# A change to a kernel

A Trainium2 kernel in raw Bass. Each change is traced through the code before it is run; then its result is given, and at the end why.

## The inputs

From the reference program:

~~~python
kernel_name = 'mk_gnn_preln_d1_gnn_r8_5a7bb6'
~~~

The reference program's inputs, by name, type and shape:

~~~text
x: float32 [12500, 16]
src: int32 [400000]
dst: int32 [400000]
edge_attr_8: float32 [400000, 8]
L0_gnn_edge_w: float32 [3, 8, 256]
L0_gnn_edge_b: float32 [3, 256]
L0_gnn_root_w: float32 [3, 16, 16]
L0_gnn_root_b: float32 [3, 16]
L0_gnn_bn_gamma: float32 [2, 16]
L0_gnn_bn_beta: float32 [2, 16]
L0_gnn_pred_w: float32 [16, 16]
L0_gnn_pred_b: float32 [16]
~~~

## The kernel

This version passes the check below. Parts that the changes do not touch are left out, as marked.

~~~python
from contextlib import ExitStack
import concourse.bass as bass
from concourse import mybir
P = 128
ALU = mybir.AluOpType
ACT = mybir.ActivationFunctionType
AX_X = mybir.AxisListType.X
F32 = mybir.dt.float32
F32R = mybir.dt.float32r
I16 = mybir.dt.int16
I32 = mybir.dt.int32
U8 = mybir.dt.uint8
TILES = 25
RUN = 5
BLOCKS = TILES // RUN
PICKS = (10, 10, 11)
MOST = max(PICKS)
FOLD = 4
FINE = 28
ROWS = 448
PASSES = 2 * FOLD - 1
BANKS = 4
SLOTS = 5
PAIR = 2
GANG = 4
SPAN = 100
SHIFTS = 4
QUAD = 4
HALF = MOST - 5
KEYS = 3
TURNS = 3
BREATH = 7
TRIPLE = 3
WIN = 32
FAR_WIN = 112
NODE_P = 125
ROOM = 4
SUB = 4
EPS = 1e-5
CREDIT = SLOTS
def gnn_kernel(nc, x, src, dst, edge_attr, edge_w, edge_b, root_w, root_b, gamma, beta, pred_w, pred_b, out):
    N, D = x.shape
    E, F = edge_attr.shape
    L = edge_w.shape[0]
    FD = F * D
    GE = P * TILES
    G = E // GE
    BODIES = G // SLOTS
    PER = N // NODE_P
    CHUNKS = PER // SUB
    CN = NODE_P * SUB
    NB = G * BLOCKS
    R = -(-NB // GANG)
    QROUNDS = QUAD * BLOCKS // GANG
    FAR = -(-N // FAR_WIN)
    assert E == G * GE and G == BODIES * SLOTS and FD == P and D * (F + 1) <= 512
    assert GANG * WIN == P and QROUNDS * SPAN <= 512 and NB == BLOCKS * G
    assert N == NODE_P * PER and PER == CHUNKS * SUB and CHUNKS % SLOTS == 0 and CN <= 512
    SELW = FINE * D
    HALF_P = P // 2
    PLACES = FINE * ROWS
    assert SELW <= 512 and PLACES >= N and 2 * ROWS == PASSES * P
    table = nc.dram_tensor("node_table", [PLACES, D], F32, kind="Internal").ap()
    keys = nc.dram_tensor("edge_keys", [G, MOST * P], I16, kind="Internal").ap()
    def picks(g):
        return PICKS[g % len(PICKS)]
    def fetches(g):
        return TILES - picks(g)
    def first_pick(g):
        return MOST - picks(g)
    def parts(g):
        return slice(first_pick(g), HALF), slice(HALF, MOST)
    def total(of, k):
        return k // G * sum(map(of, range(G))) + sum(map(of, range(k % G)))
    def picks_before(k):
        return total(picks, k)
    def blocks_of(a, tail=""):
        return a.rearrange(f"(n p j) {tail} -> n p j {tail}", p=P, j=RUN)
    src_b, dst_b, ea_b = blocks_of(src), blocks_of(dst), blocks_of(edge_attr, "f")
    with ExitStack() as ctx:
        def sb(name, shape, dt=F32):
            return ctx.enter_context(nc.sbuf_tensor(name, shape, dt))
        def ps(name, shape):
            return ctx.enter_context(nc.psum_tensor(name, shape, F32))
        def sem(name):
            return ctx.enter_context(nc.semaphore(name))
        idx = [sb(f"idx{u}", [P, TILES - min(PICKS)], I32) for u in range(SLOTS)]
        ea = [sb(f"ea{u}", [P, TILES, F]) for u in range(SLOTS)]
        WIDTH = D + FD
# ... lines 90 to 94 left out
        x_far = xbig[:, 0:RUN * WIDTH].rearrange("p (a b) -> p a b", b=WIDTH)
        hot = [sb("hot0", [P, TILES, WIN])]
        hot += [rows_room[:, i * TILES * WIN:(i + 1) * TILES * WIN].rearrange("p (t w) -> p t w", w=WIN)
                for i in range(TRIPLE - 1)]
        h_room = sb("h_room", [P, ROOM * SUB * NODE_P])
# ... lines 100 to 106 left out
        fine = sb("fine", [P, G, MOST], U8)
        mask = [sb(f"mask{i}", [P, MOST, FINE], U8) for i in range(PAIR)]
        spread = sb("spread", [P, HALF, D, FINE])
        nodes = sb("nodes", [P, PASSES, D, FINE], F32R)
        pad = sb("pad", [PLACES - N, D])
        NODES = FOLD * SELW
# ... lines 113 to 117 left out
        slide = sb("slide", [P, R])
        merge = [sb(f"merge{i}", [P, SPAN]) for i in range(SHIFTS)]
        far_i = sb("far_i", [P, 1], I32)
        KEYED = MOST * P
        USED = max(PER * D, NODES)
        assert G <= P and KEYED <= HALF * SELW and PER * D <= HALF * SELW
        key16 = key_all[0:G, KEYS - 1, :, :]
        fine_f = spread[0:G, :, :, :].rearrange("p a b c -> p (a b c)")[:, 0:KEYED].rearrange("g (t p) -> g t p", p=P)
        low_at = max(USED + NB * RUN, 2 * NODES)
        src_at = low_at + 3 * R * GANG
        SOURCES = (BLOCKS - BLOCKS // 2) * RUN * P
        assert N + WIN < 1 << 15 and src_at + SOURCES + KEYED <= TRIPLE * TILES * WIDTH
        src_rows = xbig[0:G, src_at:src_at + SOURCES].bitcast(I32)
        by_tile = src_rows.rearrange("g (a p j) -> g a j p", a=SOURCES // (RUN * P), j=RUN)
# ... lines 132 to 160 left out
        eps = sb("eps", [P, 1])
        z = [sb(f"z{i}", [P, D + FD]) for i in range(PAIR)]
        zT = sb("zT", [P, QROUNDS, SPAN])
        zxT = sb("zxT", [D, QROUNDS, SPAN])
        low_c = sb("low_c", [G, BLOCKS])
        ones = sb("ones", [P, P])
        far_p = sb("far_p", [P, 1])
        far_a = sb("far_a", [P, 1])
        ln_m = sb("ln_m", [NODE_P, PER])
        ln_v = sb("ln_v", [NODE_P, PER])
        ln_r = sb("ln_r", [NODE_P, PER])
        bn_s = spread[0:D, :, :, :].rearrange("p a b c -> p (a b c)")[:, 0:CHUNKS * 6].rearrange("d (c s) -> d c s", s=6)
        bn_m = sb("bn_m", [D, 2])
        bn_d = sb("bn_d", [D, 1])
        bn_r = sb("bn_r", [D, 1])
        bn_a = sb("bn_a", [D, 1])
        bn_t = sb("bn_t", [D, 1])
        bn_b = sb("bn_b", [D, 1])
        bn_diag = sb("bn_diag", [D, 2 * D])
        far_idx, far_ea, far_rel = (
            distance[i][:].rearrange("p a b -> p (a b)").bitcast(dt)[:, 0:n]
            for i, dt, n in ((0, I32, RUN), (1, F32, RUN * F), (2, F32, RUN)))
        far_ea = far_ea.rearrange("p (j f) -> p j f", f=F)
        far_hot = spread[:].rearrange("p a b c -> p (a b c)")[:, 0:RUN * FAR_WIN].rearrange("p (j w) -> p j w", w=FAR_WIN)
        far_z = z[0][0:FAR_WIN, :]
        far_zT = zT[:].rearrange("p q w -> p (q w)")[:, 0:FAR_WIN]
        far_zxT = zxT[:].rearrange("p q w -> p (q w)")[:, 0:FAR_WIN]
        far_col = sb("far_col", [P, 1])
        far_col_i = sb("far_col_i", [P, 1], I32)
        bank = [ps(f"bank{i}", [P, 512]) for i in range(8)]
        QUADS = -(-G // QUAD)
        p_z = [bank[i][:, 0:D + FD] for i in range(PAIR)]
        p_zT, p_zxT = bank[2][:, 0:SPAN], bank[2][0:D, SPAN:2 * SPAN]
        p_agg = [bank[2][q % GANG * WIN:q % GANG * WIN + D, q // GANG * SPAN:(q // GANG + 1) * SPAN]
                 for q in range(QROUNDS)]
        p_far, p_far_agg = bank[0][0:FAR_WIN, 0:D + FD], bank[1][0:D, 0:FAR_WIN]
        p_farT, p_farxT = bank[2][:, 0:FAR_WIN], bank[2][0:D, FAR_WIN:2 * FAR_WIN]
        p_sel = [bank[3 + i][:, 0:SELW] for i in range(BANKS)]
        p_t = [bank[i][0:NODE_P, 0:SUB * D].rearrange("p (m d) -> p m d", d=D) for i in range(TURNS)]
        WIDE = TILES * F
        assert PAIR * WIDE + FAR_WIN <= 512
        p_ea = [bank[7][:, i * WIDE:(i + 1) * WIDE].rearrange("p (j f) -> p j f", f=F) for i in range(PAIR)]
        p_col = bank[7][:, PAIR * WIDE:PAIR * WIDE + FAR_WIN]
        p_norm = bank[6][0:NODE_P, 0:2 * D]
        p_r = [bank[i][0:D, 0:CN].rearrange("d (m p) -> d m p", m=SUB) for i in range(TURNS, 2 * TURNS)]
        p_root = [bank[TURNS + i // GANG][i % GANG * WIN:i % GANG * WIN + D, 0:CN].rearrange("d (m p) -> d m p", m=SUB)
                  for i in range(2 * GANG)]
        s_const = sem("const_loaded")
        s_dst = sem("dst_loaded")
        s_iota = sem("iota_done")
        s_v = sem("vector_step")
        s_base = sem("base_step")
        s_baseT = sem("base_step_of_tensor")
        s_flag = sem("flag_ready")
        s_ident = sem("ident_ready")
        s_var = sem("variance_ready")
        s_std = sem("std_ready")
        s_rows = sem("rows_ready")
        s_table = sem("table_written")
        s_w = sem("weights_set")
        s_stats = sem("chunk_stats")
        s_bn = sem("norm_ready")
        s_first = sem("chunk_in_agg")
        s_stage = sem("chunk_staged")
# ... lines 225 to 246 left out
        s_low = sem("low_onehot_ready")
        s_pick = sem("tile_picked")
        s_taken = sem("pick_taken")
        s_mask = sem("masks_ready")
# ... lines 251 to 257 left out
        s_merge = sem("merge_onehot_ready")
        s_z = sem("round_copied")
        s_T = sem("sums_transposed")
        s_zT = sem("transposed_copied")
        s_mm = sem("messages_ready")
        s_add = sem("messages_added")
        s_x = sem("x_loaded")
        s_out = sem("output_written")
# ... lines 266 to 279 left out
        def chunk_of(c):
            return agg[:, 0:N].rearrange("d (p m) -> d m p", m=PER)[:, bass.ds(c * SUB, SUB), :]
        def run_of(c):
            return agg[:, c * CN:(c + 1) * CN].rearrange("d (m p) -> d m p", m=SUB)
        def bodies(eng):
            for b in range(BODIES):
                yield b, b == 0, b == BODIES - 1
        def node_chunks(eng, n0):
            for c in range(CHUNKS):
                yield c, c % SLOTS, n0 + c
        def rounds_done(g):
            return R if g == G - 1 else BLOCKS * (g + 1) // GANG
        def rounds_of(g):
            return range(rounds_done(g - 1) if g else 0, rounds_done(g))
        def stepped(k):
            return k // G * R + rounds_done(k % G)
        def summed(k):
            return k // G * R + -(-(k % G + 1) * BLOCKS // GANG)
        def quad_rounds(q):
            return range(q * QROUNDS, min((q + 1) * QROUNDS, R))
        def landed(eng, layer, g):
            done = sum(fetches(i) for i in range(g % SLOTS, g + 1, SLOTS))
            every = sum(fetches(i) for i in range(g % SLOTS, G, SLOTS))
            eng.wait_ge(s_gath[g % SLOTS], (layer * every + done) * 16)
        def ends_quad(g):
            return g % QUAD == QUAD - 1 or g == G - 1
        def apart(eng):
            eng.sem_inc(s_mark, 1)
        def farthest(eng):
            eng.wait_ge(s_flag, 1)
            return eng.value_load(far_i[0:1, 0:1], min_val=0, max_val=N + WIN)
        @block.sync
        def _(sp):
# ... lines 313 to 321 left out
            def write_table(layer):
                sp.wait_ge(s_rows, layer + 1)
                sp.dma_start(table[0:N, :].rearrange("(p m) d -> p m d", m=PER), rows).then_inc(s_table, 16)
                sp.wait_ge(s_table, layer * 16 + 16)
                sp.wait_ge(s_padw, 16)
                by_row = table.rearrange("(r f) d -> r (f d)", f=FINE)
                whole = (FOLD - 1) * P
                sp.dma_start(nodes_raw[:, 0:FOLD - 1, :, :].rearrange("p k f d -> p k (f d)"),
                             by_row[0:whole, :].rearrange("(k p) x -> p k x", p=P)).then_inc(s_nload, 16)
                for i in range(2):
                    sp.dma_start(nodes_raw[i * HALF_P:(i + 1) * HALF_P, FOLD - 1, :, :].rearrange("p f d -> p (f d)"),
                                 by_row[whole:ROWS, :]).then_inc(s_nload, 16)
            def load_far(layer):
                with sp.Fori(0, NB) as n:
                    sp.wait_ge(s_fgo, layer * NB + n + 1)
                    sp.dma_start(far_idx, src_b[bass.ds(n, 1), :, :].rearrange("n p j -> (n p) j")).then_inc(s_fload, 16)
                    sp.dma_start(far_ea, ea_b[bass.ds(n, 1), :, :, :].rearrange("n p j f -> (n p) j f")
                                 ).then_inc(s_fload, 16)
            def load_edges(layer, b, u):
                sp.wait_ge(s_prod, layer * G + b * SLOTS + (u + 1))
                n = (b * SLOTS + u) * BLOCKS
                blocks = (TILES - min(PICKS)) // RUN
                sp.dma_start(idx[u][:].rearrange("p (a j) -> p a j", j=RUN),
                             src_b[n:n + blocks, :, :].rearrange("a p j -> p a j")).then_inc(s_idx[u], 16)
                sp.dma_start(ea[u][:].rearrange("p (a j) f -> p a (j f)", j=RUN),
                             ea_b[n:n + BLOCKS, :, :, :].rearrange("a p j f -> p a (j f)")).then_inc(s_idx[u], 16)
            def load_keys(layer, b, u):
                sp.wait_ge(s_keyd, 16)
                sp.wait_ge(s_low, (layer * G + b * SLOTS) * 2 + (2 * u + 2 * CREDIT - 2))
                g = b * SLOTS + u
                sp.dma_start(key[u % KEYS][:, first_pick(g):MOST, :].rearrange("p t e -> p (t e)"),
                             keys[g:g + 1, first_pick(g) * P:MOST * P].to_broadcast([P, picks(g) * P])).then_inc(s_key[u], 16)
            AHEAD = 2
            def load_others(layer):
                for u in range(AHEAD, SLOTS):
                    load_keys(layer, 0, u)
                for b in range(1, BODIES):
                    for u in range(SLOTS):
                        load_edges(layer, b, u)
                        load_keys(layer, b, u)
                far = farthest(sp)
                with sp.If(far > WIN - 1):
                    load_far(layer)
                sp.sem_inc(s_mark, 1)
# ... lines 366 to 388 left out
        def _(pool):
# ... lines 390 to 393 left out
            def gather_far(layer):
                with pool.Fori(0, NB) as n:
                    pool.wait_ge(s_fload, (layer * NB + n) * 32 + 32)
                    apart(pool)
                    for j in range(RUN):
                        pool.indirect_dma_start(
                            out=x_far[:, j, 0:D], out_offset=None, in_=table[:, :],
                            in_offset=bass.IndirectOffsetOnAxis(ap=far_idx[:, j:j + 1], axis=0),
                        ).then_inc(s_fgath, 16)
            def gather(layer):
                pool.wait_ge(s_table, layer * 16 + 16)
                apart(pool)
                for b in range(BODIES):
                    for u in range(SLOTS):
# ... lines 408 to 412 left out
                        for j in range(fetches(b * SLOTS + u)):
                            if j == BREATH and b * SLOTS + u:
                                landed(pool, layer, b * SLOTS + u - 1)
                            pool.indirect_dma_start(
# ... lines 417 to 419 left out
                far = farthest(pool)
                with pool.If(far > WIN - 1):
                    gather_far(layer)
                pool.sem_inc(s_mark, 1)
# ... lines 424 to 426 left out
        def _(dve):
            steps = [0]
            def step(ins):
                steps[0] += 1
                ins.then_inc(s_v, 1)
                dve.wait_ge(s_v, steps[0])
# ... lines 433 to 471 left out
            def cells(of, tiles, j):
                return of[:, tiles, :].rearrange("g (a j) p -> g a j p", j=j)
# ... lines 474 to 488 left out
            for c in range(-(-MOST // GANG)):
                some = min(GANG, MOST - c * GANG)
                dve.wait_ge(s_fineT, c + 1)
                nc.vector.tensor_copy(fine[:, :, c * GANG:c * GANG + some].rearrange("p g t -> p t g"),
                                      bank[c][:, 0:some * G].rearrange("p (t g) -> p t g", g=G)).then_inc(s_fine, 1)
            dve.wait_ge(s_dst, 32)
            step(nc.vector.tensor_copy(dst_at, dst_at.bitcast(I32)))
# ... lines 496 to 528 left out
            def set_weights(layer):
                nc.vector.tensor_copy(w_now[:], w_all[:, bass.ds(layer, 1), :].rearrange("p l o -> p (l o)"))
                nc.vector.tensor_copy(eb_now[:], eb_all[:, bass.ds(layer, 1), :].rearrange("p l o -> p (l o)"))
                nc.vector.tensor_copy(rw_now[:], rw_all[:, bass.ds(layer, 1), :].rearrange("p l o -> p (l o)")
                                      ).then_inc(s_w, 1)
            def root_sums(layer):
                for c, u, n in node_chunks(dve, layer * 2 * CHUNKS):
                    dve.wait_ge(s_root, n + (1 + CREDIT))
                    nc.vector.tensor_scalar(run_of(c), p_root[c % len(p_root)], rb_all[:, bass.ds(layer, 1)], None,
                                            ALU.add).then_inc(s_node, 1)
                dve.wait_ge(s_node, (layer * 2 + 1) * CHUNKS + CREDIT)
                apart(dve)
            def segments_far(layer):
                with dve.Fori(0, NB) as n:
# ... lines 543 to 545 left out
                    nc.vector.tensor_scalar(far_rel, dst_rel[:, bass.ds(n, 1), :].rearrange("p n j -> p (n j)"),
                                            float(FAR_WIN - WIN), None, ALU.add).then_inc(s_fv, 1)
                    nc.vector.tensor_scalar(far_col[:], base_f[:, bass.ds(n, 1)], float(WIN - FAR_WIN), None,
                                            ALU.add).then_inc(s_fv, 1)
                    dve.wait_ge(s_fload, m0 * 32 + 32)
# ... lines 551 to 569 left out
            def onehots(buf, rel):
                _, tiles, wide = buf.shape
                return nc.vector.tensor_tensor(
                    buf, p_col[:, 0:wide].unsqueeze(1).to_broadcast([P, tiles, wide]),
                    rel.unsqueeze(2).to_broadcast([P, tiles, wide]), ALU.is_equal)
            def products(buf, rows_of, features):
                tiles = buf.shape[1]
                xj = rows_of.unsqueeze(2).to_broadcast([P, tiles, F, D])
                ef = features.unsqueeze(3).to_broadcast([P, tiles, F, D])
                return nc.vector.tensor_tensor(
                    buf[:, :, D:D + FD].rearrange("p j (f d) -> p j f d", d=D), xj, ef, ALU.mult)
            def split_nodes(layer):
                dve.wait_ge(s_keyd, 16)
# ... lines 583 to 594 left out
            def compare_targets(layer, b, u):
                k = layer * G + b * SLOTS + u
                if k >= TRIPLE:
                    dve.wait_ge(s_round, summed(k - TRIPLE))
                n = (b * SLOTS + u) * BLOCKS
                onehots(hot[(b * SLOTS + u) % TRIPLE][:], dst_rel[:, n:n + BLOCKS, :].rearrange("p n j -> p (n j)")).then_inc(s_hot, 1)
            def set_masks(layer, b, u):
                k = layer * G + b * SLOTS + u
                g = b * SLOTS + u
                here = slice(first_pick(g), MOST)
                n = picks(g)
                if k > 1:
                    dve.wait_ge(s_taken, picks_before(k - 1))
                nc.vector.tensor_tensor(
                    mask[k % PAIR][:, here, :], p_col[:, 0:FINE].unsqueeze(1).to_broadcast([P, n, FINE]),
                    fine[:, g, here].unsqueeze(2).to_broadcast([P, n, FINE]),
                    ALU.is_equal).then_inc(s_mask, 1)
            def take_picks(layer, b, u, half):
                k = layer * G + b * SLOTS + u
                part = parts(k % G)[half]
                t0, t1 = part.start, part.stop
                before = picks_before(k)
                dve.wait_ge(s_mask, k + 1)
                dve.wait_ge(s_xg, k * 2 + half)
                for t in range(t0, t1):
                    n = before + t - first_pick(k % G)
                    dve.wait_ge(s_pick, n + 1)
                    nc.vector.tensor_tensor(
                        spread[:, t - t0, :, :],
                        mask[k % PAIR][:, t, :].unsqueeze(1).to_broadcast([P, D, FINE]),
                        p_sel[n % BANKS].rearrange("p (d f) -> p d f", d=D), ALU.mult).then_inc(s_taken, 1)
                dve.wait_ge(s_taken, n + 1)
                nc.vector.tensor_reduce(xg[u % SLOTS][:, TILES - MOST + t0:TILES - MOST + t1, :],
                                        spread[:, 0:t1 - t0, :, :], AX_X, ALU.add).then_inc(s_xg, 1)
            def multiply_picked(layer, b, u):
                k = layer * G + b * SLOTS + u
                dve.wait_ge(s_ea, k + 1)
                dve.wait_ge(s_xg, k * 2 + 2)
                if k >= TRIPLE:
                    dve.wait_ge(s_round, summed(k - TRIPLE))
                taken = slice(fetches(k % G), TILES)
                products(xw[k % TRIPLE][:, taken, :], xg[u][:, taken, :], p_ea[k % PAIR][:, taken, :])
            def multiply_fetched(layer, b, u):
                k = layer * G + b * SLOTS + u
                landed(dve, layer, b * SLOTS + u)
                here = slice(0, fetches(k % G))
                products(xw[k % TRIPLE][:, here, :], xg[u][:, here, :],
                         p_ea[k % PAIR][:, here, :]).then_inc(s_prod, 1)
            def set_merges(layer, g):
                for r in rounds_of(g):
                    n = layer * R + r
                    if n >= SHIFTS:
                        dve.wait_ge(s_T, n - SHIFTS + 1)
                    nc.vector.tensor_scalar(merge[r % SHIFTS][:], p_col[:, 0:SPAN], slide[:, r:r + 1], None,
                                            ALU.is_equal).then_inc(s_merge, 1)
            def read_bases(rounds):
                return [dve.value_load(base_i[0:1, r:r + 1], min_val=0, max_val=N - 1) for r in rounds]
            def add_quad(layer, q, bases):
                rounds = quad_rounds(q)
                dve.wait_ge(s_mm, layer * QUADS + q + 1)
                for r, base in zip(rounds, bases):
                    here = agg[:, bass.ds(base, SPAN)]
                    dve.wait_ge(s_add, layer * R + r + CREDIT)
                    nc.vector.tensor_tensor(here, here, p_agg[r % QROUNDS], ALU.add).then_inc(s_add, 1)
            def copy_features(layer, b, u):
                body = layer * BODIES + b + u // SLOTS
                k = layer * G + b * SLOTS + u
                u = u % SLOTS
                dve.wait_ge(s_idx[u], body * 32 + 32)
                dve.wait_ge(s_prod, k + CREDIT - 1)
                nc.vector.tensor_copy(p_ea[k % PAIR], ea[u][:]).then_inc(s_ea, 1)
            def segments(layer):
                copy_features(layer, 0, 0)
# ... lines 668 to 671 left out
                for b, first, last in bodies(dve):
                    for u in range(SLOTS):
                        another = not (last and u == SLOTS - 1)
                        g = b * SLOTS + u
                        ended = quad_rounds((g - 1) // QUAD) if g and ends_quad(g - 1) else range(0)
                        under_picked = (len(ended) + 1) // 2
                        multiply_picked(layer, b, u)
                        bases = read_bases(ended[:under_picked])
                        multiply_fetched(layer, b, u)
                        bases += read_bases(ended[under_picked:])
                        set_merges(layer, g)
                        if another:
# ... lines 684 to 686 left out
                            take_picks(layer, b, u + 1, 1)
                        if not (last and u >= SLOTS - 2):
                            set_masks(layer, b, u + 2)
                        if g and ends_quad(g - 1):
                            add_quad(layer, (g - 1) // QUAD, bases)
                add_quad(layer, QUADS - 1, read_bases(quad_rounds(QUADS - 1)))
                dve.wait_ge(s_add, layer * R + (R + CREDIT))
                apart(dve)
                far = farthest(dve)
                with dve.If(far > WIN - 1):
                    segments_far(layer)
                dve.sem_inc(s_mark, 1)
# ... lines 699 to 704 left out
            BN_STEPS = 6
            for layer in range(L - 1):
                segments(layer)
                taken = [0]
                def link(ins):
                    taken[0] += 1
                    ins.then_inc(s_v, 1)
                    dve.wait_ge(s_v, layer * BN_STEPS + (steps[0] + taken[0]))
# ... lines 713 to 729 left out
                dve.wait_ge(s_norm, layer + 1)
                dve.wait_ge(s_node, (layer * 2 + 2) * CHUNKS + CREDIT)
                apart(dve)
                scale, shift = (p_norm[:, i * D:(i + 1) * D].unsqueeze(1).to_broadcast([NODE_P, PER, D])
                                for i in range(2))
                link(nc.vector.tensor_tensor(rows, rows, scale, ALU.mult))
                link(nc.vector.tensor_tensor(rows, rows, shift, ALU.add))
                assert taken[0] == BN_STEPS
                nc.vector.tensor_scalar(rows, rows, 0.0, None, ALU.max).then_inc(s_rows, 1)
                compare_targets(layer + 1, 0, 0)
# ... lines 740 to 744 left out
            for c, u, n in node_chunks(dve, (2 * L - 1) * CHUNKS):
                dve.wait_ge(s_root, n + (1 + CREDIT))
                nc.vector.tensor_tensor(rows[:, bass.ds(c * SUB, SUB), :], p_t[u % TURNS],
                                        x_nm[:, bass.ds(c * SUB, SUB), :], ALU.add).then_inc(s_node, 1)
            dve.wait_ge(s_node, 2 * L * CHUNKS + CREDIT)
            nc.vector.tensor_tensor(rows, rows, pb[:].unsqueeze(1).to_broadcast([NODE_P, PER, D]),
                                    ALU.add).then_inc(s_rows, 1)
        @block.scalar
        def _(act):
            act.dma_start(src_rows, src.rearrange("(g e) -> g e", g=G)[:, GE - SOURCES:GE]).then_inc(s_src, 16)
            act.wait_ge(s_var, 1)
            nc.scalar.activation(ln_v[:], ln_v[:], ACT.Sqrt, bias=eps[0:NODE_P, :], scale=1.0 / D).then_inc(s_std, 1)
            act.dma_start(dst_at.bitcast(I32)[:, NB // 2:NB, :],
                          dst_b[NB // 2:NB, :, :].rearrange("n p j -> p n j")).then_inc(s_dst, 16)
            act.wait_ge(s_rows, 1)
            for cb in range(CHUNKS // SLOTS):
                if cb == 1:
                    act.wait_ge(s_key16, 1)
                    act.dma_start(keys, key16.rearrange("g t p -> g (t p)")).then_inc(s_keyd, 16)
                for u in range(SLOTS):
                    c = cb * SLOTS + u
                    nc.scalar.activation(stage[u], rows[:, bass.ds(c * SUB, SUB), :], ACT.Copy).then_inc(s_stage, 1)
                for u in range(SLOTS):
                    c = cb * SLOTS + u
                    act.wait_ge(s_chT, cb * SLOTS + (u + 1))
                    nc.scalar.activation(chunk_of(c), p_r[u % TURNS], ACT.Copy).then_inc(s_first, 1)
            act.wait_ge(s_first, CHUNKS)
            def normed(number, function=ACT.Relu, chunk=run_of, **norm):
                for c, u, n in node_chunks(act, number * CHUNKS):
                    act.wait_ge(s_root, n + 1)
                    nc.scalar.activation(hT[u][:], chunk(c), function, **norm).then_inc(s_hT, 1)
            normed(0)
            def copy_rounds(layer, g):
                for r in rounds_of(g):
                    n = layer * R + r
                    act.wait_ge(s_round, n + 1)
                    if n >= PAIR:
                        act.wait_ge(s_T, n - PAIR + 1)
                    nc.scalar.activation(z[r % PAIR][:], p_z[r % PAIR], ACT.Copy).then_inc(s_z, 1)
            def copy_transposed(layer, g):
                for r in rounds_of(g):
                    if r % QROUNDS == 0 and layer + r:
                        act.wait_ge(s_mm, layer * QUADS + r // QROUNDS)
                    act.wait_ge(s_T, layer * R + r + 1)
                    nc.scalar.activation(zT[:, r % QROUNDS, :], p_zT, ACT.Copy)
                    nc.scalar.activation(zxT[:, r % QROUNDS, :], p_zxT, ACT.Copy).then_inc(s_zT, 1)
            def copy_segments_far(layer):
                with act.Fori(0, NB) as n:
                    with act.Fori(0, FAR) as w:
                        m = (layer * NB + n) * FAR + w
                        act.wait_ge(s_fseg, m + 1)
                        nc.scalar.activation(far_z, p_far, ACT.Copy).then_inc(s_fz, 1)
                        act.wait_ge(s_fT, m + 1)
                        nc.scalar.activation(far_zT, p_farT, ACT.Copy)
                        nc.scalar.activation(far_zxT, p_farxT, ACT.Copy).then_inc(s_fzT, 1)
            def compare_keys(layer, b, u, half, between=None):
                body = layer * BODIES + b + u // SLOTS
                k = layer * G + b * SLOTS + u
                u = u % SLOTS
                tiles = parts(k % G)[half]
                act.wait_ge(s_key[u], body * 16 + 16)
                if k:
                    act.wait_ge(s_pick, picks_before(k - 1) + parts((k - 1) % G)[half].stop - first_pick((k - 1) % G))
                before = k * (4 * FOLD) + half * 2 * FOLD
                act.wait_ge(s_dist, before + 1)
                for f in range(FOLD):
                    nc.scalar.activation(distance[f][:, 0:tiles.stop - tiles.start, :], key[u % KEYS][:, tiles, :], ACT.Abs,
                                         bias=low_id[:, f:f + 1]).then_inc(s_dist, 1)
                if between is not None:
                    copy_rounds(layer, between)
                for f in range(FOLD):
                    act.wait_ge(s_dist, before + f + 2)
                    nc.scalar.activation(low_hot[:, f, tiles, :], distance[f][:, 0:tiles.stop - tiles.start, :], ACT.Relu,
                                                bias=one[:], scale=-1.0).then_inc(s_dist, 1)
                act.wait_ge(s_dist, before + 2 * FOLD + 1)
                act.sem_inc(s_low, 1)
            def copy_picked_rows(layer, b, u):
                k = layer * G + b * SLOTS + u
                act.wait_ge(s_xg, k * 2 + 2)
                if k >= TRIPLE:
                    act.wait_ge(s_round, summed(k - TRIPLE))
                taken = slice(fetches(k % G), TILES)
                nc.scalar.activation(xw[k % TRIPLE][:, taken, 0:D], xg[u][:, taken, :], ACT.Copy).then_inc(s_xc, 1)
            def copy_fetched_rows(layer, b, u):
                k = layer * G + b * SLOTS + u
                landed(act, layer, b * SLOTS + u)
                here = slice(0, fetches(k % G))
                nc.scalar.activation(xw[k % TRIPLE][:, here, 0:D], xg[u][:, here, :], ACT.Copy).then_inc(s_xc, 1)
            def copy_segments(layer):
                for u, half in ((0, 0), (0, 1), (1, 0), (1, 1)):
                    compare_keys(layer, 0, u, half)
                for b, first, last in bodies(act):
                    for u in range(SLOTS):
                        g = b * SLOTS + u
                        copy_picked_rows(layer, b, u)
                        copy_fetched_rows(layer, b, u)
                        if g:
                            copy_transposed(layer, g - 1)
                        if not (last and u >= SLOTS - 2):
                            compare_keys(layer, b, u + 2, 0)
                            compare_keys(layer, b, u + 2, 1, between=g)
                        else:
                            copy_rounds(layer, g)
                copy_transposed(layer, G - 1)
                far = farthest(act)
                with act.If(far > WIN - 1):
                    copy_segments_far(layer)
                act.sem_inc(s_mark, 1)
            for layer in range(L - 1):
                copy_segments(layer)
                for c, u, n in node_chunks(act, (layer * 2 + 1) * CHUNKS):
                    act.wait_ge(s_root, n + (1 + CREDIT))
                    nc.scalar.activation(rows[:, bass.ds(c * SUB, SUB), :], p_t[u % TURNS], ACT.Copy).then_inc(s_node, 1)
                act.wait_ge(s_var, layer + 2)
                nc.scalar.activation(bn_d[:], bn_m[:, 1:2], ACT.Sqrt, bias=eps[0:D, :]).then_inc(s_std, 1)
                act.wait_ge(s_bn, layer + 1)
                normed(layer * 2 + 2, bias=bn_b[:], scale=bn_a[:])
            copy_segments(L - 1)
            act.wait_ge(s_bn, L)
            normed(2 * L - 1, chunk=chunk_of)
        @block.tensor
        def _(pe):
            for _ in range(CREDIT):
                pe.sem_inc(s_root, 1)
            pe.wait_ge(s_ident, 1)
            pe.wait_ge(s_finef, 1)
            for c in range(-(-MOST // GANG)):
                for t in range(c * GANG, min(c * GANG + GANG, MOST)):
                    last = nc.tensor.transpose(bank[c][:, t % GANG * G:(t % GANG + 1) * G], fine_f[:, t, :], ident[0:G, 0:G])
                last.then_inc(s_fineT, 1)
            def find_bases():
                pe.wait_ge(s_fine, -(-MOST // GANG))
                pe.wait_ge(s_base, 1)
                for c in range(BLOCKS):
                    to = bank[0][0:G, c * P:(c + 1) * P] if c < GANG else bank[2][0:G, 0:P]
                    last = nc.tensor.transpose(to, low_p[:, c * G:(c + 1) * G], ident[:])
                last.then_inc(s_baseT, 1)
                pe.wait_ge(s_base, 2)
                nc.tensor.matmul(bank[1][:, 0:GANG * G], ones[0:G, :], low_d[:, 0:GANG * G], start=True, stop=True)
                nc.tensor.matmul(bank[2][:, P:P + G], ones[0:G, :], low_d[:, GANG * G:NB], start=True,
                                 stop=True).then_inc(s_baseT, 1)
                pe.wait_ge(s_base, 3)
                nc.tensor.transpose(bank[0][0:1, 0:P], far_p[:], ident[:]).then_inc(s_baseT, 1)
            for cb in range(CHUNKS // SLOTS):
                if cb == CHUNKS // SLOTS - 2:
                    find_bases()
                for u in range(SLOTS):
# ... lines 892 to 894 left out
                    for m in range(SUB):
                        last = nc.tensor.transpose(p_r[u % TURNS][:, m, :], stage[u][:, m, :],
                                                   ident[0:NODE_P, 0:NODE_P])
                    last.then_inc(s_chT, 1)
            pe.wait_ge(s_first, CHUNKS)
            def root_products(layer):
                pe.wait_ge(s_w, layer + 1)
                apart(pe)
                for c, u, n in node_chunks(pe, layer * 2 * CHUNKS):
                    pe.wait_ge(s_hT, layer * CHUNKS + c + 1)
                    pe.wait_ge(s_node, max(n - len(p_root) + 1, n - c) + CREDIT)
                    nc.tensor.matmul(p_root[c % len(p_root)], rw_now[:], hT[u][:], start=True, stop=True).then_inc(s_root, 1)
            root_products(0)
            def sum_round(layer, r):
                n = layer * R + r
                if n >= PAIR:
                    pe.wait_ge(s_z, n - PAIR + 1)
                blocks = range(r * GANG, min((r + 1) * GANG, NB))
                for j in range(RUN):
                    for at in blocks:
                        g, t, c = at // BLOCKS, at % BLOCKS * RUN + j, at % GANG
                        done = nc.tensor.matmul(p_z[r % PAIR][c * WIN:(c + 1) * WIN, :], hot[g % TRIPLE][:, t, :],
                                                xw[(layer * G + g) % TRIPLE][:, t, :], start=j == 0, stop=j == RUN - 1)
                done.then_inc(s_round, 1)
            def segment_sums_far(layer):
                with pe.Fori(0, NB) as n:
                    pe.wait_ge(s_fprod, layer * NB + n + 1)
                    apart(pe)
                    with pe.Fori(0, FAR) as w:
                        m = (layer * NB + n) * FAR + w
                        pe.wait_ge(s_fhot, m + 1)
                        for j in range(RUN):
                            last = nc.tensor.matmul(p_far, far_hot[:, j, :], x_far[:, j, :], start=j == 0,
                                                    stop=j == RUN - 1)
                        last.then_inc(s_fseg, 1)
                        pe.wait_ge(s_fz, m + 1)
                        nc.tensor.transpose(p_farT, far_z[:, D:D + FD], ident[0:FAR_WIN, 0:FAR_WIN])
                        nc.tensor.transpose(p_farxT, far_z[:, 0:D], ident[0:FAR_WIN, 0:FAR_WIN]).then_inc(s_fT, 1)
                        pe.wait_ge(s_fzT, m + 1)
                        nc.tensor.matmul(p_far_agg, w_now[:], far_zT, start=True, stop=False)
                        nc.tensor.matmul(p_far_agg, eb_now[:], far_zxT, start=False, stop=True).then_inc(s_fmm, 1)
            def pick(layer, b, u, t):
                k = layer * G + b * SLOTS + u
                for half, tiles in enumerate(parts(k % G)):
                    if t == tiles.start:
                        pe.wait_ge(s_low, k * 2 + (half + 1 + 2 * CREDIT))
                place_in_all = picks_before(k) + t - first_pick(k % G)
                if place_in_all >= BANKS:
                    pe.wait_ge(s_taken, place_in_all - BANKS + 1)
                for i in range(PASSES):
                    last = nc.tensor.matmul(
                        p_sel[place_in_all % BANKS], low_hot[:, i // 2, t, :],
                        nodes[:, i, :, :].rearrange("p d f -> p (d f)"), start=i == 0, stop=i == PASSES - 1)
                last.then_inc(s_pick, 1)
            def transpose_round(layer, r):
                n = layer * R + r
                pe.wait_ge(s_z, n + 1)
                pe.wait_ge(s_merge, n + 1)
                if n:
                    pe.wait_ge(s_zT, n)
                pe.wait_ge(s_add, layer * R + r - r % QROUNDS + CREDIT)
                nc.tensor.matmul(p_zT, z[r % PAIR][:, D:D + FD], merge[r % SHIFTS][:], start=True, stop=True)
                nc.tensor.matmul(p_zxT, z[r % PAIR][:, 0:D], merge[r % SHIFTS][:], start=True, stop=True).then_inc(s_T, 1)
            def messages_of(layer, q):
                rounds = quad_rounds(q)
                count = len(rounds)
                pe.wait_ge(s_zT, layer * R + rounds[-1] + 1)
                for first in range(0, count, GANG):
                    some = range(first, min(first + GANG, count))
                    for q in some:
                        nc.tensor.matmul(p_agg[q], w_now[:], zT[:, q, :], start=True, stop=False)
                    for q in some:
                        last = nc.tensor.matmul(p_agg[q], eb_now[:], zxT[:, q, :], start=False, stop=True)
                last.then_inc(s_mm, 1)
            def segment_sums(layer):
                pe.wait_ge(s_nodes, layer + 1)
                apart(pe)
                pe.wait_ge(s_node, (layer * 2 + 1) * CHUNKS + CREDIT)
                apart(pe)
                for t in range(first_pick(0), MOST):
                    pick(layer, 0, 0, t)
                for b, first, last in bodies(pe):
                    for u in range(SLOTS):
                        g = b * SLOTS + u
                        k = layer * G + g
                        ended = list(rounds_of(g - 1)) if g else []
                        for t in range(MOST):
                            if not (last and u == SLOTS - 1) and t >= first_pick(g + 1):
                                pick(layer, b, u + 1, t)
                            if t in (1, 3) and t // 2 < len(ended):
                                transpose_round(layer, ended[t // 2])
                            if t == 7 and ended and ends_quad(g - 1):
                                messages_of(layer, (g - 1) // QUAD)
                        pe.wait_ge(s_hot, k + 1)
                        pe.wait_ge(s_xc, 2 * k + 2)
                        pe.wait_ge(s_prod, k + (1 + CREDIT))
                        for r in rounds_of(g):
                            sum_round(layer, r)
                for r in rounds_of(G - 1):
                    transpose_round(layer, r)
                messages_of(layer, QUADS - 1)
                far = farthest(pe)
                with pe.If(far > WIN - 1):
                    segment_sums_far(layer)
                pe.sem_inc(s_mark, 1)
            for layer in range(L - 1):
                segment_sums(layer)
                pe.wait_ge(s_sum, layer + 1)
                for c, u, n in node_chunks(pe, (layer * 2 + 1) * CHUNKS):
                    pe.wait_ge(s_node, n + (CREDIT - 1))
                    apart(pe)
                    for m in range(SUB):
                        last = nc.tensor.transpose(p_t[u % TURNS][:, m, :], chunk_of(c)[:, m, :], ident[0:D, 0:D])
                    last.then_inc(s_root, 1)
                pe.wait_ge(s_diag, layer + 1)
                apart(pe)
                nc.tensor.matmul(p_norm, ones[0:D, 0:NODE_P], bn_diag[:], start=True, stop=True).then_inc(s_norm, 1)
                root_products(layer + 1)
            segment_sums(L - 1)
            for c, u, n in node_chunks(pe, (2 * L - 1) * CHUNKS):
                pe.wait_ge(s_hT, L * CHUNKS + c + 1)
                pe.wait_ge(s_node, n + (CREDIT - 1))
                apart(pe)
                for m in range(SUB):
                    last = nc.tensor.matmul(p_t[u % TURNS][:, m, :], hT[u][:, m, :], pw[:], start=True, stop=True)
                last.then_inc(s_root, 1)
def kernel(**inputs):
    import numpy as _np
    import concourse.bacc as _bacc
    from concourse import mybir as _mybir
# ... lines 1025 to 1034 left out
    for name, a in laid.items():
        a = _np.ascontiguousarray(a)
        arrays[f"in_{name}"] = a
        args.append(nc.dram_tensor(f"in_{name}", a.shape, _mybir.dt.from_np(a.dtype), kind="ExternalInput").ap())
    o = nc.dram_tensor("out_x", w["x"].shape, _mybir.dt.float32, kind="ExternalOutput").ap()
# ... lines 1040 to 1043 left out
~~~

## The check

Each version is built for the chip and then run in the instruction-level simulator with its race detector on. The run must end, and the outputs must be finite and agree with the reference within bounds. A version can fail by a data race, a semaphore race, a deadlock, NaN or inf, wrong values, a read of memory that it has not written, or a refusal by the build. The simulator fills memory that was never written with NaN and refuses most reads of bytes that still belong to an earlier tile.

## Change 1, to the kernel above

~~~diff
--- before.py
+++ after.py
@@ -26,6 +26,8 @@
 SPAN = 100
 SHIFTS = 4
 QUAD = 4
+MERGE_AT = 3
+SEND_AT = 8
 HALF = MOST - 5
 KEYS = 3
 TURNS = 3
@@ -190,8 +192,11 @@
         bank = [ps(f"bank{i}", [P, 512]) for i in range(8)]
         QUADS = -(-G // QUAD)
         p_z = [bank[i][:, 0:D + FD] for i in range(PAIR)]
-        p_zT, p_zxT = bank[2][:, 0:SPAN], bank[2][0:D, SPAN:2 * SPAN]
-        p_agg = [bank[2][q % GANG * WIN:q % GANG * WIN + D, q // GANG * SPAN:(q // GANG + 1) * SPAN]
+        p_zT = [bank[2][:, i * 2 * SPAN:i * 2 * SPAN + SPAN] for i in range(PAIR)]
+        p_zxT = [bank[2][0:D, i * 2 * SPAN + SPAN:(i + 1) * 2 * SPAN] for i in range(PAIR)]
+        SIDE = D + FD
+        assert SIDE + 2 * SPAN <= 512 and PAIR * 2 * SPAN <= 512 and QROUNDS <= 2 * GANG
+        p_agg = [bank[0][q % GANG * WIN:q % GANG * WIN + D, SIDE + q // GANG * SPAN:SIDE + (q // GANG + 1) * SPAN]
                  for q in range(QROUNDS)]
         p_far, p_far_agg = bank[0][0:FAR_WIN, 0:D + FD], bank[1][0:D, 0:FAR_WIN]
         p_farT, p_farxT = bank[2][:, 0:FAR_WIN], bank[2][0:D, FAR_WIN:2 * FAR_WIN]
@@ -781,13 +786,14 @@
                     if n >= PAIR:
                         act.wait_ge(s_T, n - PAIR + 1)
                     nc.scalar.activation(z[r % PAIR][:], p_z[r % PAIR], ACT.Copy).then_inc(s_z, 1)
-            def copy_transposed(layer, g):
-                for r in rounds_of(g):
-                    if r % QROUNDS == 0 and layer + r:
+            def copy_transposed(layer, rounds):
+                for r in rounds:
+                    n = layer * R + r
+                    if r % QROUNDS == 0 and n:
                         act.wait_ge(s_mm, layer * QUADS + r // QROUNDS)
-                    act.wait_ge(s_T, layer * R + r + 1)
-                    nc.scalar.activation(zT[:, r % QROUNDS, :], p_zT, ACT.Copy)
-                    nc.scalar.activation(zxT[:, r % QROUNDS, :], p_zxT, ACT.Copy).then_inc(s_zT, 1)
+                    act.wait_ge(s_T, n + 1)
+                    nc.scalar.activation(zT[:, r % QROUNDS, :], p_zT[n % PAIR], ACT.Copy)
+                    nc.scalar.activation(zxT[:, r % QROUNDS, :], p_zxT[n % PAIR], ACT.Copy).then_inc(s_zT, 1)
             def copy_segments_far(layer):
                 with act.Fori(0, NB) as n:
                     with act.Fori(0, FAR) as w:
@@ -803,15 +809,15 @@
                 u = u % SLOTS
                 tiles = parts(k % G)[half]
                 act.wait_ge(s_key[u], body * 16 + 16)
-                if k:
-                    act.wait_ge(s_pick, picks_before(k - 1) + parts((k - 1) % G)[half].stop - first_pick((k - 1) % G))
                 before = k * (4 * FOLD) + half * 2 * FOLD
                 act.wait_ge(s_dist, before + 1)
                 for f in range(FOLD):
                     nc.scalar.activation(distance[f][:, 0:tiles.stop - tiles.start, :], key[u % KEYS][:, tiles, :], ACT.Abs,
                                          bias=low_id[:, f:f + 1]).then_inc(s_dist, 1)
                 if between is not None:
-                    copy_rounds(layer, between)
+                    between()
+                if k:
+                    act.wait_ge(s_pick, picks_before(k - 1) + parts((k - 1) % G)[half].stop - first_pick((k - 1) % G))
                 for f in range(FOLD):
                     act.wait_ge(s_dist, before + f + 2)
                     nc.scalar.activation(low_hot[:, f, tiles, :], distance[f][:, 0:tiles.stop - tiles.start, :], ACT.Relu,
@@ -838,14 +844,14 @@
                         g = b * SLOTS + u
                         copy_picked_rows(layer, b, u)
                         copy_fetched_rows(layer, b, u)
-                        if g:
-                            copy_transposed(layer, g - 1)
+                        ended = rounds_of(g - 1) if g else range(0)
                         if not (last and u >= SLOTS - 2):
-                            compare_keys(layer, b, u + 2, 0)
-                            compare_keys(layer, b, u + 2, 1, between=g)
+                            compare_keys(layer, b, u + 2, 0, lambda: copy_transposed(layer, ended))
+                            compare_keys(layer, b, u + 2, 1, lambda: copy_rounds(layer, g))
                         else:
+                            copy_transposed(layer, ended)
                             copy_rounds(layer, g)
-                copy_transposed(layer, G - 1)
+                copy_transposed(layer, rounds_of(G - 1))
                 far = farthest(act)
                 with act.If(far > WIN - 1):
                     copy_segments_far(layer)
@@ -950,15 +956,15 @@
                 n = layer * R + r
                 pe.wait_ge(s_z, n + 1)
                 pe.wait_ge(s_merge, n + 1)
-                if n:
-                    pe.wait_ge(s_zT, n)
-                pe.wait_ge(s_add, layer * R + r - r % QROUNDS + CREDIT)
-                nc.tensor.matmul(p_zT, z[r % PAIR][:, D:D + FD], merge[r % SHIFTS][:], start=True, stop=True)
-                nc.tensor.matmul(p_zxT, z[r % PAIR][:, 0:D], merge[r % SHIFTS][:], start=True, stop=True).then_inc(s_T, 1)
+                if n >= PAIR:
+                    pe.wait_ge(s_zT, n - PAIR + 1)
+                nc.tensor.matmul(p_zT[n % PAIR], z[r % PAIR][:, D:D + FD], merge[r % SHIFTS][:], start=True, stop=True)
+                nc.tensor.matmul(p_zxT[n % PAIR], z[r % PAIR][:, 0:D], merge[r % SHIFTS][:], start=True, stop=True).then_inc(s_T, 1)
             def messages_of(layer, q):
                 rounds = quad_rounds(q)
                 count = len(rounds)
                 pe.wait_ge(s_zT, layer * R + rounds[-1] + 1)
+                pe.wait_ge(s_add, layer * R + rounds[0] + CREDIT)
                 for first in range(0, count, GANG):
                     some = range(first, min(first + GANG, count))
                     for q in some:
@@ -981,9 +987,10 @@
                         for t in range(MOST):
                             if not (last and u == SLOTS - 1) and t >= first_pick(g + 1):
                                 pick(layer, b, u + 1, t)
-                            if t in (1, 3) and t // 2 < len(ended):
-                                transpose_round(layer, ended[t // 2])
-                            if t == 7 and ended and ends_quad(g - 1):
+                            if t == MERGE_AT:
+                                for r in ended:
+                                    transpose_round(layer, r)
+                            if t == SEND_AT and ended and ends_quad(g - 1):
                                 messages_of(layer, (g - 1) // QUAD)
                         pe.wait_ge(s_hot, k + 1)
                         pe.wait_ge(s_xc, 2 * k + 2)
~~~

### Trace

1. Hunks in order.
- Constants: `MERGE_AT = 3`, `SEND_AT = 8`.
- PSUM: `p_zT` and `p_zxT` become pairs, both in bank 2. `p_agg` moves from bank 2 to bank 0, at columns from `SIDE`.
- ACT `copy_transposed`: takes a list of rounds and reads slot `n % PAIR`.
- ACT `compare_keys`: the `s_pick` wait moves behind the distance loop and `between()`.
- ACT `copy_segments`: `copy_transposed` moves into half 0, `copy_rounds` stays in half 1.
- PE `transpose_round`: the `s_zT` wait becomes `n - PAIR + 1`, and the `s_add` wait goes.
- PE `messages_of`: gains an `s_add` wait.
- PE `segment_sums`: all ended rounds are merged at t = 3, messages go at t = 8.

2. Shapes. `FD == P` gives 128, and `SELW = 28*D <= 512` gives D at most 18. With D = 16 and F = 8, SIDE = 144. `p_agg` for q = 0..3 takes columns 144:244 at partitions 0, 32, 64, 96, and q = 4 takes 244:344 at partition 0. Bank 2 holds slot 0 in 0:200 and slot 1 in 200:400. Each output fits one bank, and every start partition is a multiple of 32. No build refusal arises here.

3. Accumulation bits. Does a `start=True` on a neighbour in the bank break an open group? In `messages_of`, q = 0..3 start in four quadrants and are stopped before q = 4 starts in quadrant 0. `sum_round` runs wholly before or after on PE, whose matmuls complete in program order. In bank 2 each output is a single start-and-stop matmul. A start clears bits, not data, so finished sums survive.

4. Slots of `p_zT`, by bytes. Round n = 2 writes slot 0 after `s_zT >= 1`, which ACT posts on the `p_zxT` copy of round 0, behind its `p_zT` copy on the same strict FIFO queue. Round 3 waits for 2 in the same way. An odd R does no harm at a layer boundary, because the slot and the wait both use n. Byte reuse is closed by `pe.wait_ge(s_zT, n - PAIR + 1)`.

5. Bank 2, by bank. `rounds_done` for g = 0..4 is 1, 2, 3, 5, 6, so g = 3 ends rounds 3 and 4. PE at g = 4, t = 3 then issues both transposes. Round 3 writes slot 1 and its second matmul raises `s_T` to 4.
ACT passes `act.wait_ge(s_T, n + 1)` and reads `p_zT[1]` on all 128 partitions of bank 2. PE goes on to round 4, slot 0, also bank 2 and all four quadrants. Its waits are `s_z >= 5`, `s_merge >= 5` and `s_zT >= 3`.
Could one of these imply that ACT has finished round 3? That needs `s_zT >= 4`. `s_z` 5 comes from `copy_rounds` of g = 3, which ACT runs before this `copy_transposed`. `s_merge` comes from DVE `set_merges`. None orders the two accesses. The removed wait, `s_zT >= n` = 4, was the one that did.

6. Weight of step 5. The Trainium skill's PSUM page says TensorE writing while ScalarE reads the same bank and quadrant collides even at disjoint columns, and that the hardware does not arbitrate. Separate columns therefore do not close step 5. The overlap is also probable in time: PE issues round 4 straight after round 3, exactly when ACT is released. The check counts a bank conflict as a data race. The question stays open against the kernel.

7. Bank 0, PE against DVE. At g = 4 PE sends quad 0 into `p_agg` in bank 0, raising `s_mm` to 1. DVE `add_quad` waits for that and reads `p_agg[0..4]` in bank 0. PE then finishes its picks, waits on `s_hot`, `s_xc` and `s_prod` for k = 4, and runs `sum_round` for rounds_of(4), which is round 5, in `p_z[1]`, bank 1.
At g = 5 rounds_done is 7, so round 6 writes `p_z[0]`, bank 0. Its `s_prod` wait is for k = 5. DVE issues `multiply_fetched` of g = 5 after `add_quad` of iteration 4, so this particular write probably follows the adds.
For an even round at the sending g: quad 1 ends at g = 7 and is sent at g = 8. rounds_done(7) = 10 and rounds_done(8) = 11, so round 10 is summed at g = 8, in bank 0. It waits for `s_prod` of k = 8, which DVE posts before that iteration's `add_quad`. No `s_add` wait stands between `messages_of` and `sum_round`. If G exceeds 8, round 10 writing columns 0:144 is unordered with DVE reading columns from 144, in the same quadrants.

8. Bank 0, ACT against DVE. `copy_rounds` of g = 8 reads `p_z[0]` for round 10, while `add_quad` of quad 1 reads `p_agg`. ACT waits on `s_round` and `s_T`, never `s_add`. The PSUM page counts reads by two engines as a collision as well. This is a further unordered pair under the same condition on G.

9. `p_agg` reuse by bytes. `messages_of` now waits `s_add >= layer*R + rounds[0] + CREDIT`. For quad 1 that is 5 + CREDIT, all five adds of quad 0, so stale overwriting is closed. `zT` is still guarded by the `s_mm` wait at r = 5.

10. Deadlock. At g = 4 PE holds at t = 8 for `s_zT >= 5`. ACT supplies it in half 0, after only `s_key` and `s_dist` and the `s_T` that PE posted at t = 3. ACT then waits for half-0 picks of tile g + 1, which stop at t = 5 and precede t = 8. Half 1 needs all picks up to t = 10. PE sends messages first, with `s_zT` already given, then picks on. `s_z` for the ended rounds was posted an iteration earlier. No cycle shows.

11. `compare_keys` order. The distance tiles are written before the `s_pick` wait, but only ACT touches them in this loop. `low_hot`, which PE reads, is still written behind that wait. The lambdas run within the iteration that makes them, so `g` and `ended` hold the intended values.

12. Forecast. The byte-level waits and the wait order close, and no wrong value follows from the layout. The first fault met is in bank 2: ACT reads one slot of `p_zT` while PE writes the other, from the first pair of merged rounds with no ordering wait. The bank 0 pairs of steps 7 and 8 follow. A data race by PSUM bank is expected. A pass remains possible only if overlap is judged by bytes alone.

Verdict before the run: it fails with a data race (chance of passing: 27 in 100).

### Result

The version failed with a data race.

~~~text
PsumBankConflict: PSUM bank conflict (core 0): Activation READ(bank2) and the earlier PE WRITE(bank2) both use PSUM bank 2, partitions 0-31, and nothing orders them: the earlier instruction is PE instruction #638 and engine Activation is only synchronized with PE instructions through #637.
Prior Instruction I-63958 :  PE Matmult wait:S[transposed_copied]>=3 out=[dt.float32@bank2_set:[[512, 128], [1, 100]]] in=[dt.float32@merge0_set:[[100, 128], [1, 100]], dt.float32@z0_set+16:[[144, 128], [1, 128]]] start_tensor_calc=True stop_tensor_calc=True tile_size=(128, 128) tile_position=(0, 0) 
Current Instruction I-45459 : ACT Activation wait:S[sums_transposed]>=4 out=[dt.float32@zT_set+300:[[500, 128], [1, 100]]] in=[dt.float32@bank2_set+200:[[512, 128], [1, 100]], 0, 1, 0] func=ActivationFunctionType.Copy 
~~~

## Trying a fix

Step 5 found this: Activation's `p_zT[1]` read, waiting `sums_transposed` 4, is unordered with PE #638, which waits only `transposed_copied` 3. Writes and copies of bank 2 must alternate per merged group, keeping both slots. Steps 7 and 8 show bank 0 lacking an `s_add` wait before even sums.

~~~diff
--- before.py
+++ after.py
@@ -792,5 +792,5 @@
                     if r % QROUNDS == 0 and n:
                         act.wait_ge(s_mm, layer * QUADS + r // QROUNDS)
-                    act.wait_ge(s_T, n + 1)
+                    act.wait_ge(s_T, layer * R + rounds[-1] + 1)
                     nc.scalar.activation(zT[:, r % QROUNDS, :], p_zT[n % PAIR], ACT.Copy)
                     nc.scalar.activation(zxT[:, r % QROUNDS, :], p_zxT[n % PAIR], ACT.Copy).then_inc(s_zT, 1)
@@ -914,4 +914,6 @@
             def sum_round(layer, r):
                 n = layer * R + r
+                if r % PAIR == 0:
+                    pe.wait_ge(s_add, layer * R + r - r % QROUNDS + CREDIT)
                 if n >= PAIR:
                     pe.wait_ge(s_z, n - PAIR + 1)
@@ -953,10 +955,10 @@
                         nodes[:, i, :, :].rearrange("p d f -> p (d f)"), start=i == 0, stop=i == PASSES - 1)
                 last.then_inc(s_pick, 1)
-            def transpose_round(layer, r):
+            def transpose_round(layer, r, copied):
                 n = layer * R + r
                 pe.wait_ge(s_z, n + 1)
                 pe.wait_ge(s_merge, n + 1)
-                if n >= PAIR:
-                    pe.wait_ge(s_zT, n - PAIR + 1)
+                if copied:
+                    pe.wait_ge(s_zT, copied)
                 nc.tensor.matmul(p_zT[n % PAIR], z[r % PAIR][:, D:D + FD], merge[r % SHIFTS][:], start=True, stop=True)
                 nc.tensor.matmul(p_zxT[n % PAIR], z[r % PAIR][:, 0:D], merge[r % SHIFTS][:], start=True, stop=True).then_inc(s_T, 1)
@@ -990,5 +992,5 @@
                             if t == MERGE_AT:
                                 for r in ended:
-                                    transpose_round(layer, r)
+                                    transpose_round(layer, r, layer * R + ended[0])
                             if t == SEND_AT and ended and ends_quad(g - 1):
                                 messages_of(layer, (g - 1) // QUAD)
@@ -999,5 +1001,5 @@
                             sum_round(layer, r)
                 for r in rounds_of(G - 1):
-                    transpose_round(layer, r)
+                    transpose_round(layer, r, layer * R + rounds_of(G - 1)[0])
                 messages_of(layer, QUADS - 1)
                 far = farthest(pe)
~~~

ACT starts copying only after the group's last transpose, and PE starts the next group only after every earlier copy. A group has at most two rounds, so two slots suffice. Even sums follow all adds of earlier quads, which also orders ACT's reads of `p_z[0]`. The new `s_add` wait risks deadlock through left-out DVE lines, but printed DVE work reaches `add_quad` without the sum being held. A pass is likely. Chance of passing: 85 in 100.

The patched version passed the check.

The run confirms the patched version as a whole, not on a chip. It cures bank 2; the bank 0 `s_add` wait was not tested alone. "must alternate per merged group" is false: alternating per round would also do. The try drops step 7's condition, G above 8. The printed code lacks the bank 0 order at every G that `G == BODIES * SLOTS` allows, as the hindsight below shows. Given up are the copy of a group's first round during its second transpose, and even sums during earlier adds.

## Why change 1 failed

The rule is that a TensorE write and a ScalarE read of one PSUM bank and quadrant need an order even at disjoint columns; it comes from the message and the Trainium skill's PSUM page. Before the change `pe.wait_ge(s_zT, n)` gave that order. Overlap on a chip would raise `PSUM_COLLISION` and could return wrong data, by that page's measurements.

The trace in hindsight. Step 5 decided it, and step 6 supplied the bank rule; both hold. The result settles the doubt left in step 12, whether overlap is judged by bytes alone: separate columns of one bank were refused.

The bank 0 pairs of steps 7 and 8 were never reported by a run. Their condition, G above 8, is too narrow. G is a multiple of 5, and at G = 5 `rounds_done(4)` is R = 7. Even round 6 is then summed into bank 0 at g = 4, with only `s_prod` of k = 4, which DVE posts before `add_quad` of quad 0. Step 7's "which is round 5" at g = 4 therefore holds only for G above 5. The patched version keeps `p_agg` in bank 0 and closes them with an `s_add` wait before each even round of `sum_round`; its pass does not show whether that wait was required by the check.

To carry over. When a PSUM buffer is split into two slots in one bank and the producer's wait is loosened by a slot, check the other slot too: accesses by two different engines to one bank and quadrant need an order even at disjoint columns, and even when both are reads.
